# A change to a kernel

A Trainium2 kernel in raw Bass. Each change is traced through the code before it is run; then its result is given, and at the end why.

## The inputs

From the reference program:

~~~python
kernel_name = 'mk_prb_d4_jaxref_r8_b8c64a'
~~~

The reference program's inputs, by name, type and shape:

~~~text
L0_attn_x: float32 [16, 256, 128]
L0_attn_norm_weight: float32 [128]
L0_attn_Wk: float32 [64, 128]
L0_attn_Wv: float32 [128, 128]
L0_attn_Wq: float32 [64, 128]
L0_attn_eta: float32 [64]
L0_attn_Wout: float32 [128, 128]
L0_ffn_W1: float32 [512, 128]
L0_ffn_b1: float32 [512]
L0_ffn_W2: float32 [128, 512]
L0_ffn_b2: float32 [128]
L1_attn_norm_g: float32 [128]
L1_attn_norm_b: float32 [128]
L1_attn_qw: float32 [128, 128]
L1_attn_kw: float32 [128, 128]
L1_attn_vw: float32 [128, 128]
L1_attn_ow: float32 [128, 128]
L1_attn_ob: float32 [128]
L1_attn_ffn_norm_g: float32 [128]
L1_attn_ffn_norm_b: float32 [128]
L1_attn_w1: float32 [256, 128]
L1_attn_b1: float32 [256]
L1_attn_w2: float32 [128, 256]
L1_attn_b2: float32 [128]
L1_ffn_gate_w: float32 [128, 4]
L1_ffn_gate_b: float32 [4]
L1_ffn_dp_w1: float32 [128, 64]
L1_ffn_dp_b1: float32 [64]
L1_ffn_dp_w2: float32 [64, 1]
L1_ffn_dp_b2: float32 [1]
L1_ffn_ew1: float32 [4, 128, 256]
L1_ffn_eb1: float32 [4, 256]
L1_ffn_ew2: float32 [4, 256, 128]
L1_ffn_eb2: float32 [4, 128]
L2_attn_mem_W: float32 [128, 128]
L2_attn_mem_b: float32 [128]
L2_attn_P: float32 [10, 128]
L2_attn_Wi: float32 [128, 128]
L2_attn_bi: float32 [128]
L2_attn_Wl1: float32 [128, 128]
L2_attn_bl1: float32 [128]
L2_attn_Wl2: float32 [128, 128]
L2_attn_bl2: float32 [128]
L2_attn_Wo: float32 [128, 128]
L2_attn_bo: float32 [128]
L2_attn_fgate: float32 [1]
L2_attn_lrate: float32 [1]
L2_attn_Wg: float32 [128, 256]
L2_attn_bg: float32 [128]
L2_attn_W1: float32 [512, 128]
L2_attn_b1: float32 [512]
L2_attn_W2: float32 [128, 512]
L2_attn_b2: float32 [128]
L2_attn_g1: float32 [128]
L2_attn_be1: float32 [128]
L2_attn_g2: float32 [128]
L2_attn_be2: float32 [128]
L2_attn_g3: float32 [128]
L2_attn_be3: float32 [128]
L2_ffn_gate: float32 [128, 8]
L2_ffn_W1: float32 [8, 128, 512]
L2_ffn_b1: float32 [8, 512]
L2_ffn_W2: float32 [8, 512, 128]
L2_ffn_b2: float32 [8, 128]
L2_ffn_Ws1: float32 [128, 512]
L2_ffn_bs1: float32 [512]
L2_ffn_Ws2: float32 [512, 128]
L2_ffn_bs2: float32 [128]
L3_attn_w_qkv: float32 [384, 128]
L3_attn_b_qkv: float32 [384]
L3_attn_w_out: float32 [128, 128]
L3_attn_b_out: float32 [128]
L3_ffn_w1: float32 [8, 128, 512]
L3_ffn_b1: float32 [8, 512]
L3_ffn_w2: float32 [8, 512, 128]
L3_ffn_b2: float32 [8, 128]
L3_ffn_gate_w: float32 [128, 8]
L3_ffn_gate_b: float32 [8]
~~~

## The kernel

This version passes the check below. Parts that the changes do not touch are left out, as marked.

~~~python
import itertools
from collections import namedtuple
from contextlib import ExitStack
import numpy as np
import concourse.bass as bass
from concourse import mybir
ALU = mybir.AluOpType
ACT = mybir.ActivationFunctionType
F32 = mybir.dt.float32
I32 = mybir.dt.int32
BF16 = mybir.dt.bfloat16
AX = mybir.AxisListType.X
T = 4096
NB, S = 16, 256
TW = 512
NT = T // TW
# ... lines 17 to 23 left out
WEIGHTS = [
    ("wi", 128), ("wl1", 128), ("wl2", 128), ("memT", 128), ("wo2", 128), ("wg", 256),
    ("w21", 512), ("w22", 512), ("ws1", 512), ("ws2", 512), ("pT", 10),
    ("qkv", 384), ("w3o", 128), ("b2r", 128),
]
BIASES = [
# ... lines 30 to 35 left out
    ("bqkv", 3), ("bo3", 1), ("m3b1", 32), ("gb3", 8), ("bv3", 128),
]
CONSTS = [
    ("gin", 8), ("ident", 128), ("gout", 8), ("one", 128), ("mean", 128), ("blk", 128), ("hid", 16),
# ... lines 40 to 54 left out
def constants():
# ... lines 56 to 60 left out
    c["blk"] = (p[:, None] // C == p[None, :] // C)
# ... lines 62 to 100 left out
        self.sem, self.base = sem, base
# ... lines 102 to 104 left out
def program(nc, xT, early, wts, bia, con, m1, m2, m3, outT):
    with ExitStack() as ctx:
# ... lines 107 to 126 left out
        BIG = [sb(f"big{i}", [128, T]) for i in range(4)] + [KE[:, 0, :], KE[:, 1, :]]
# ... lines 128 to 132 left out
        TMP = sb("tmp", [128, 9, TW])
        G3T = sb("g3", [128, 768])
        SM = sb("sm", [128, 680])
        PS = ctx.enter_context(nc.psum_tensor("ps", [128, 8, 512], F32))
        def W(n, a=0, b=None):
            if n in EAT:
                o, w = EAT[n]
                return MW[:, 2048 + o + a:2048 + o + (w if b is None else b)]
            o, w = WAT[n]
            return WT[:, o + a:o + (w if b is None else b)]
        def B(n, a=0, b=None):
            o, w = BAT[n]
            return BI[:, o + a:o + (w if b is None else b)]
        def K(n, a=0, b=None):
            if n in EAT:
                return W(n, a, b)
            o, w = CAT[n]
            return CO[:, o + a:o + (w if b is None else b)]
# ... lines 151 to 159 left out
        def mm(e, out, lhsT, rhs, start=True, stop=True):
            return e.matmul(out, lhsT, rhs, start=start, stop=stop)
# ... lines 162 to 164 left out
        def act(e, out, in_, f, scale=1.0, bias=None, **kw):
            if f == ACT.Copy:
                return e.activation(out, in_, f, scale=scale, **kw)
            return e.activation(out, in_, f, bias=0.0 if bias is None else bias,
                                scale=scale, **kw)
# ... lines 170 to 183 left out
        def sl(t):
            return slice(t * TW, (t + 1) * TW)
# ... lines 186 to 212 left out
        VT, X, XN, XR, KB, EK, Q, U8 = BIG
# ... lines 214 to 249 left out
        def ln_act(e, q):
            act(e, rooted[:, q.i:q.i + 1], K(q.eps), ACT.Sqrt)
            for s in range(NT + 3):
# ... lines 253 to 258 left out
                if 0 < s <= NT:
                    t = s - 1
                    e.wait_ge(ln_cols, NT * q.i + t + 1)
                    act(e, rst(t), PS[:, 2 + t % 2, 0:4], ACT.Sqrt, bias=K(q.eps)).then_inc(ln_sqrt, 1)
                if s > 2 and q.be is not None:
                    t = s - 3
                    e.wait_ge(ln_norm, NT * q.i + t + 1)
                    act(e, q.dst[:, sl(t)], q.dst[:, sl(t)], ACT.Identity, bias=B(q.be)).then_inc(ln_beta, 1)
# ... lines 267 to 317 left out
        def first_norm_act(e):
            e.wait_ge(n0_eps, 1)
            for s in range(NT + 1):
# ... lines 321 to 325 left out
                if s > 0:
                    t = s - 1
                    e.wait_ge(ln_cols, t + 1)
                    act(e, rst2(t)[:, 0:4], PS[:, 2 + t % 2, 0:4], ACT.Sqrt, bias=K("eps5")).then_inc(n0_sqrt, 1)
                    act(e, rst2(t)[:, 4:8], PS[:, 2 + t % 2, 0:4], ACT.Sqrt, scale=1.0 + 1e-6, bias=eps11).then_inc(n0_sqrt, 1)
                if s in (4, 5):
                    e.wait_ge(s_e, 16)
                    act(e, TMP[:, 3 + s, :], W("f1" if s == 4 else "f2"), ACT.Abs, accum_out=qs[:, s - 4:s - 3]).then_inc(tq_sum, 1)
# ... lines 334 to 357 left out
        def quant_round_dve(e, dn, n, j):
            ts(e, W(n), W(n), qs[:, 4 + j:5 + j], 1.0, MU, MN).then_inc(dv, 1); e.wait_ge(dv, dn.up())
            ts(e, W(n), W(n), -1.0, RND, MX, AD).then_inc(dv, 1); e.wait_ge(dv, dn.up())
            ts(e, W(n), W(n), -RND, None, AD).then_inc(dv, 1); dn.up()
# ... lines 362 to 382 left out
        def ffn_act(e, h0, t0, nh, func, b1, a=0, b=NT):
            for g in range(a * nh, b * nh):
                e.wait_ge(ff_h, h0 + g + 1)
                act(e, TMP[:, g % 4, :], PS[:, g % 3, :], func, bias=b1(g % nh)).then_inc(ff_act, 1)
        def ffn_dve(e, t0, x0, bias, dst, a, b=None, tiles=range(NT)):
            for t in tiles:
                e.wait_ge(ff_o, t0 + t + 1)
                stt(e, dst[:, sl(t)], PS[:, 4 + t % 2, :], bias, a[:, sl(t)], AD, AD).then_inc(ff_fin, 1)
# ... lines 391 to 398 left out
        def kqv_pe(e):
            for t in range(NT):
                if t > 1:
                    e.wait_ge(*kq_kphi(t - 1))
                mm(e, PS[:, t % 2, :], W("wk"), XR[:, sl(t)]).then_inc(kq_k.sem, 1)
                if t > 1:
                    e.wait_ge(*kq_qphi(t - 1))
                mm(e, PS[:, 2 + t % 2, :], W("wq"), XR[:, sl(t)]).then_inc(kq_q.sem, 1)
                if t > 1:
                    e.wait_ge(*kq_vc(t - 1))
                mm(e, PS[:, 4 + t % 2, :], W("wv"), XR[:, sl(t)]).then_inc(kq_v.sem, 1)
# ... lines 410 to 469 left out
        def chunk_pe(e, c):
# ... lines 471 to 477 left out
            mm(e, PS[:, 6, 0:128], cv(XR, c), W("wv"))
# ... lines 479 to 482 left out
        def spread_pe(e, g):
# ... lines 484 to 486 left out
            mm(e, PS[:, 7, 0:128], K("blk"), E2.rearrange("p k c s -> p (k c s)")).then_inc(tb_rep.sem, 1)
        def squares_pe(e, g):
            e.wait_ge(*tb_e5(g + 1))
            mm(e, PS[:, 7, :], K("blk"), E5.rearrange("p c t s -> p (c t s)")).then_inc(tb_vv.sem, 1)
        def first_pe(e):
            for g in range(NC + 2):
                for c in chunks(g)[:1]:
                    chunk_pe(e, c)
                if g < NC:
# ... lines 496 to 498 left out
                    mm(e, PS[:, g % 3, :], W("f1", 128 * j, 128 * j + 128), BIG[2][:, sl(t)]).then_inc(f0_h.sem, 1)
                if g > 1:
# ... lines 501 to 504 left out
                    p = mm(e, PS[:, 3 + t % 2, :], W("f2", 128 * j, 128 * j + 128), HID[:, (g - 2) % 4, :], start=(j == 0), stop=(j == 3))
# ... lines 506 to 513 left out
        def first_act(e):
            for g in range(NC):
                e.wait_ge(*f0_h(g + 1))
                act(e, HID[:, g % 4, :], PS[:, g % 3, :], ACT.Relu, bias=B("f1b", g % 4, g % 4 + 1)).then_inc(f0_act.sem, 1)
                for c in chunks(g):
                    e.wait_ge(*tb_tok(c + 1))
                    act(e, VTOK[:, c, :], PS[:, 6, 0:128], ACT.Identity, accum_out=VS[:, c:c + 1]).then_inc(tb_tokc.sem, 1)
                    act(e, EKT[:, c, :], PS[:, 6, 128:192], ACT.Identity, accum_out=EKS[:, c:c + 1]).then_inc(tb_tokc.sem, 1)
# ... lines 522 to 690 left out
        def scan_pe(e):
            cross_pe(e, 1)
            for c in range(NC):
                if c:
# ... lines 695 to 714 left out
                    mm(e, PS[:, 7, 0:96], K("blk"), exA, start=True, stop=False)
                    e.wait_ge(*sc_ex(c))
                    mm(e, PS[:, 7, 0:96].rearrange("p (j x) -> p j x", x=12)[:, :, 0:9], K("blk"), ex, start=False, stop=True).then_inc(sc_exp.sem, 1)
# ... lines 718 to 733 left out
        def scan_act(e):
            for c in range(NC):
                if c:
# ... lines 737 to 744 left out
                    for a in range(5):
                        scaled_act(e, a)
                        if a == 2:
                            e.wait_ge(*sc_dd(c))
                            act(e, exA[:, 0:92:13], one8r, ACT.Identity, scale=x10[:, 9:10]).then_inc(sc_dg.sem, 1)
                    scaled_weights_act(e, c)
                for t in range(C):
                    e.wait_ge(*sc_z(8 * c + t + 1))
                    a = act(e, Wst[:, t:t + 1], zv, ACT.Sqrt, scale=-1.0, bias=D[:, t, 9:10] if t else None)
# ... lines 754 to 762 left out
                    act(e, Pv, Wst[:, t:t + 1], ACT.Sqrt, scale=D[:, t, t:t + 1], bias=A_[:, 0, 0:1]).then_inc(sc_r.sem, 1)
# ... lines 764 to 771 left out
        def scaled_weights_act(e, c):
# ... lines 773 to 775 left out
            act(e, wcr, wc, ACT.Identity, scale=rR).then_inc(sc_vwr.sem, 1)
            e.wait_ge(*sc_vw(c))
            act(e, vwr, vw, ACT.Identity, scale=rR).then_inc(sc_vwr.sem, 1)
        def scaled_act(e, a):
            act(e, Mst[:, a, :], Mst[:, a, :], ACT.Identity, scale=Rc[:, a:a + 1]).then_inc(sc_scl.sem, 1)
# ... lines 781 to 891 left out
        def cross_dve(e, c, hf):
            if hf == 0:
                e.wait_ge(*sc_cross(c))
            tt(e, XMK[c % 2][:, 256 * hf:256 * hf + 256].rearrange("p (k n) -> p k n", k=2), PS[:, 0, 256 * hf:256 * hf + 256].rearrange("p (k n) -> p k n", k=2),
               K("blk").rearrange("p (k n) -> p k n", k=1).broadcast_to((128, 2, 128)), MU).then_inc(sc_xm.sem, 1)
# ... lines 897 to 955 left out
        def mo_pe(e):
            for s in range(NA + 2):
# ... lines 958 to 970 left out
                if 0 < s <= NA:
# ... lines 972 to 975 left out
                    mm(e, PS[:, 2 + a % 2, 0:128], TMP[:, a % 2, 0:128], W("wout")).then_inc(mo_fold.sem, 1)
# ... lines 977 to 1004 left out
        def gnorm_dev_act(e, i):
            e.wait_ge(gn_var, i + 1)
            act(e, gsc[:, 0:16], gsc[:, 0:16], ACT.Sqrt, bias=K("eps5")).then_inc(gn_sd, 1)
        def gnorm_rows_act(e, i, src, dst, rows):
            e.wait_ge(gn_ab, i + 1)
            for n in rows:
                act(e, dst[:, n * S:(n + 1) * S], src[:, n * S:(n + 1) * S], ACT.Identity,
                    scale=gsc[:, n:n + 1], bias=gsc[:, 16 + n:17 + n])
# ... lines 1013 to 1045 left out
        def qk_pe(e):
            for s in range(NU + 2):
                if s < NU:
# ... lines 1049 to 1051 left out
                    mm(e, PS[:, s % 3, :], W("k1" if s % 2 else "q1"), XG[:, sl(s // 2)]).then_inc(qk_ps.sem, 1)
# ... lines 1053 to 1112 left out
        def ret_vk_pe(e, n):
# ... lines 1114 to 1116 left out
            mm(e, PS[:, 4, 0:128], XG[:, c0:c0 + 128], W("v1"))
            mm(e, PS[:, 4, 128:256], XG[:, c0 + 128:c0 + 256], W("v1"))
# ... lines 1119 to 1123 left out
        def ret_out_pe(e, n):
# ... lines 1125 to 1127 left out
            mm(e, PS[:, 7, 0:256], W("o1"), YT[n % 2]).then_inc(re_o.sem, 1)
# ... lines 1129 to 1173 left out
        def ret_km_act(e, n):
# ... lines 1175 to 1177 left out
            for r in range(4):
                act(e, KM[i][:, r, :], KF[:, c0:c0 + S], ACT.Identity, scale=K("rm", r, r + 1)).then_inc(re_km.sem, 1)
# ... lines 1180 to 1209 left out
        def ret_sbd_dve(e, n):
# ... lines 1211 to 1213 left out
            tt(e, SBD[n % 2], PS[:, 4, 384:512], K("blk"), MU).then_inc(re_sbd.sem, 1)
# ... lines 1215 to 1245 left out
        def logits_dve(e, dn, i, n, bias, dst, bank=0):
            e.wait_ge(lg_ps, i)
            if bias is None:
                cp(e, dst[:, 0:32 * n], PS[:, bank, 0:32 * n]).then_inc(dv, 1); e.wait_ge(dv, dn.up())
            else:
                tt(e, r3(dst, n), r3(PS[:, bank, :], n),
                   bias.rearrange("p (b e) -> p b e", b=1).broadcast_to((128, 32, n)), AD).then_inc(dv, 1)
# ... lines 1253 to 1269 left out
        def gate1_hidden_pe(e, s):
            if s > 1:
                e.wait_ge(g1_act, s - 1)
            mm(e, PS[0:64, 1 + s % 2, :], W("dw1"), XN1[:, sl(s)]).then_inc(g1_h, 1)
        def gate1_ent_pe(e, t):
            e.wait_ge(g1_act, t + 1)
            for j in range(4):
                p = mm(e, PS[:, 7, 4 * t + j:4 * t + j + 1], TMP[0:64, t % 3, 128 * j:128 * j + 128], W("dw2")[0:64, :])
            p.then_inc(g1_ent, 1)
        def gate1_logits_pe(e, blocks):
            for k in blocks:
                p = mm(e, PS[:, 3, 4 * k:4 * k + 4], XN1[:, 128 * k:128 * k + 128], W("gw1"))
# ... lines 1282 to 1304 left out
        def gate1_hidden_act(e, t):
# ... lines 1306 to 1308 left out
            act(e, TMP[0:64, t % 3, :], PS[0:64, 1 + t % 2, :], ACT.Relu, bias=B("db1")[0:64, :]).then_inc(g1_act, 1)
# ... lines 1310 to 1317 left out
        def norm2_act(e):
# ... lines 1319 to 1323 left out
            act(e, ab, ab, ACT.Ln, bias=K("one")[:, 0:1]).then_inc(g1_ln, 1)
# ... lines 1325 to 1409 left out
        def de_act_(e):
            for u in range(DU):
# ... lines 1412 to 1416 left out
                for j in range(2):
                    g = 2 * u + j
                    e.wait_ge(*de_h(g + 1))
                    act(e, TMP[:, g % 4, :], PS[:, g % 3, :], ACT.Relu, bias=B("eb1", 2 * x + j, 2 * x + j + 1)).then_inc(de_act.sem, 1)
# ... lines 1421 to 1441 left out
        XN, XT, X1, H1, H2, KN, DG = BIG[1], BIG[2], BIG[3], BIG[4], BIG[5], BIG[6], BIG[7]
# ... lines 1443 to 1447 left out
        def xturn_pe(e, i, norm, banks, w):
            for f in range(FILLS):
# ... lines 1450 to 1455 left out
                for k in range(k0, k1):
                    p = mm(e, PS[:, banks[f % 3], 136 * (k - k0):136 * (k - k0) + 136], XN[:, 128 * k:128 * k + 128], w)
# ... lines 1458 to 1629 left out
        def tails_pe(e):
            e.wait_ge(xt_cv, 5)
            e.wait_ge(xt_ca, 6)
            for q_ in range(4):
                for j in range(4):
                    n0 = 256 * (4 * q_ + j) + 96
                    p = tr(e, PS[0:32, 3 + q_, 128 * j:128 * j + 128], XN[:, n0:n0 + 32])
# ... lines 1637 to 1641 left out
        def win_pe(e):
            for s in range(32 + 3):
                if s < 32:
# ... lines 1645 to 1647 left out
                    mm(e, PS[:, s % 3, 0:nk], XN[:, q0:q0 + 128], XN[:, q0 + 128 - nk:q0 + 128]).then_inc(wn_s.sem, 1)
# ... lines 1649 to 1669 left out
        def win_act(e):
            for s in range(32 + 2):
                if s < 32:
                    sc_ = TMP[:, s % 6, 0:wk(s)]
                    e.wait_ge(*wn_neg(s + 1))
                    act(e, sc_, sc_, ACT.Exp, bias=wm[:, s:s + 1], accum_out=wz[:, s:s + 1]).then_inc(wn_exp.sem, 1)
# ... lines 1676 to 1681 left out
        def win_dve(e, dn):
            e.wait_ge(*tk_tc(1))
            e.wait_ge(*tk_bc(1))
            for s in range(32 + 3):
# ... lines 1686 to 1706 left out
                if s > 2:
# ... lines 1708 to 1710 left out
                    tt(e, X1[:, q0:q0 + 128], PS[:, 3 + k % 3, 256:384], XN[:, q0:q0 + 128], AD).then_inc(wn_x.sem, 1)
# ... lines 1712 to 1718 left out
        def kun(u):
            return (XN[:, sl(u)], KN[:, sl(u)], TW) if u < NT else (W("pT"), pkn, 10)
# ... lines 1721 to 1780 left out
        def mem_pe(e):
            for s in range(NT + 4):
                if s <= NT:
# ... lines 1784 to 1786 left out
                    mm(e, PS[:, s % 2, 0:n], W("wi"), kn_).then_inc(me_kp.sem, 1)
                if 0 < s <= NT + 1:
# ... lines 1789 to 1793 left out
                    mm(e, PS[:, 2 + u % 2, 0:n], W("wl1"), TMP[:, u % 6, 0:n]).then_inc(me_h1.sem, 1)
                if 1 < s <= NT + 2:
# ... lines 1796 to 1800 left out
                    mm(e, PS[:, 4 + u % 2, 0:n], W("wl2"), TMP[:, 6 + u % 3, 0:n]).then_inc(me_h2.sem, 1)
                if s > 2:
# ... lines 1803 to 1807 left out
                    mm(e, PS[:, 6 + u % 2, 0:n], W("memT"), h2).then_inc(me_pr.sem, 1)
        def mem_act(e):
            for s in range(NT + 3):
                if s <= NT:
# ... lines 1812 to 1815 left out
                    act(e, TMP[:, s % 6, 0:n], PS[:, s % 2, 0:n], ACT.Identity, bias=B("bi")).then_inc(me_kpc.sem, 1)
                if 0 < s <= NT + 1:
# ... lines 1818 to 1822 left out
                    act(e, TMP[:, 6 + u % 3, 0:n], PS[:, 2 + u % 2, 0:n], ACT.Silu, bias=B("bl1")).then_inc(me_h1c.sem, 1)
                if s > 1:
# ... lines 1825 to 1827 left out
                    act(e, h2, PS[:, 4 + u % 2, 0:n], ACT.Silu, bias=B("bl2")).then_inc(me_h2c.sem, 1)
# ... lines 1829 to 1866 left out
        def grad_dve(e, dn):
# ... lines 1868 to 1871 left out
            stt(e, wnew, W("memT"), gsx[:, 1:2], wnew, MU, AD).then_inc(gr_new.sem, 1)
# ... lines 1873 to 1877 left out
        def gate_pe(e):
            e.wait_ge(*gr_new(1))
            for s in range(NT + 2):
# ... lines 1881 to 1884 left out
                if 0 < s <= NT:
# ... lines 1886 to 1889 left out
                    mm(e, PS[:, 2 + t % 2, :], W("wo2"), TMP[:, t % 3, :]).then_inc(mg_o.sem, 1)
                if s > 1:
# ... lines 1892 to 1895 left out
                    mm(e, PS[:, 4 + t % 2, :], W("wg", 0, 128), X1[:, sl(t)], stop=False)
                    mm(e, PS[:, 4 + t % 2, :], W("wg", 128, 256), MO[:, sl(t)], start=False).then_inc(mg_g.sem, 1)
        def gate_act(e):
            for s in range(NT + 2):
                if s < NT:
# ... lines 1901 to 1903 left out
                    act(e, TMP[:, s % 3, :], PS[:, s % 2, :], ACT.Identity, bias=B("memb")).then_inc(mg_mc.sem, 1)
                if 0 < s <= NT:
                    t = s - 1
                    e.wait_ge(*mg_o(t + 1))
                    act(e, MO[:, sl(t)], PS[:, 2 + t % 2, :], ACT.Identity, bias=B("bo2")).then_inc(mg_oc.sem, 1)
                if s > 1:
# ... lines 1910 to 1913 left out
                    act(e, TMP[:, 3 + t % 3, :], PS[:, 4 + t % 2, :], ACT.Sigmoid, bias=B("bg")).then_inc(mg_gc.sem, 1)
# ... lines 1915 to 1972 left out
                        e.wait_ge(*ex_act(g - 2))
                    mm(e, PS[:, g % 3, :], MW[:, 512 * x + 128 * j:512 * x + 128 * j + 128], TMP[:, 4 + x % 2, :]).then_inc(ex_h.sem, 1)
                    if j == 1 and x + 1 < 8:
                        ex_turn_pe(e, x + 1)
                    if j == 3 and x:
                        ex_back_pe(e, x - 1)
                if g > 1:
                    x, j = (g - 2) // 4, (g - 2) % 4
                    e.wait_ge(*ex_act(g - 1))
                    if j == 0 and x > 1:
                        e.wait_ge(*ex_y(x - 1))
                    p = mm(e, PS[:, 4 + x % 2, :], MW[:, 4096 + 512 * x + 128 * j:4096 + 512 * x + 128 * j + 128],
                           TMP[:, (g - 2) % 4, :], start=(j == 0), stop=(j == 3))
                    if j == 3:
                        p.then_inc(ex_o.sem, 1)
            ex_back_pe(e, 7)
        def routed_pe(e):
            e.wait_ge(s_a, 16)
            for k in range(8):
                if k > 1:
                    e.wait_ge(*ex_add(k - 1))
                quad(e, PS[:, 6 + k % 2, :], lambda q: BIG[6][:, 512 * k + 128 * q:512 * k + 128 * q + 128]).then_inc(ex_at.sem, 1)
        def ex_copy_act(e, x):
            e.wait_ge(*ex_t(x + 1))
            act(e, TMP[:, 4 + x % 2, :], PS[:, 3, :], ACT.Copy).then_inc(ex_xc.sem, 1)
        def ex_out_act(e, x):
            e.wait_ge(*ex_o(x + 1))
            if x > 1:
                e.wait_ge(*ex_b(x - 1))
            act(e, TMP[:, 6 + x % 2, :], PS[:, 4 + x % 2, :], ACT.Identity, bias=B("m2b2", x, x + 1)).then_inc(ex_y.sem, 1)
        def experts_act(e):
            ex_copy_act(e, 0)
            for g in range(32):
                x, j = g // 4, g % 4
                e.wait_ge(*ex_h(g + 1))
                act(e, TMP[:, g % 4, :], PS[:, g % 3, :], ACT.Gelu_apprx_tanh,
                    bias=B("m2b1", g, g + 1)).then_inc(ex_act.sem, 1)
                if j == 1:
                    if x:
                        ex_out_act(e, x - 1)
                    if x + 1 < 8:
                        ex_copy_act(e, x + 1)
            ex_out_act(e, 7)
        def experts_dve(e):
            for x in range(8):
                e.wait_ge(*ex_b(x + 1))
                for q in range(4):
                    ts(e, YO[x][:, 128 * q:128 * q + 128], PS[:, 6 + x % 2, 128 * q:128 * q + 128],
                       gx(x)[:, 136 * q + 128 + x:136 * q + 129 + x], None, MU).then_inc(ex_ts.sem, 1)
        def routed_dve(e):
            for k in range(8):
                e.wait_ge(*ex_at(k + 1))
                tt(e, X1_[:, sl(k)], X1_[:, sl(k)], PS[:, 6 + k % 2, :], AD).then_inc(ex_add.sem, 1)
        def experts_pool(e):
            e.wait_ge(s_z, 16)
            for x in range(8):
                if x:
                    e.wait_ge(s_s[x - 1], 64)
                e.wait_ge(*ex_ts(4 * x + 4))
                for q in range(4):
                    c = 4 * x + q
                    e.indirect_dma_start(d_acc, bass.IndirectOffsetOnAxis(ap=IX[:, c:c + 1], axis=0),
                                         YO[x][:, 128 * q:128 * q + 128], None, compute_op=AD).then_inc(s_s[x], 16)
        def experts_sp(e):
            e.wait_ge(s_s[7], 64)
            e.dma_start(BIG[6][:, :].rearrange("p (b d) -> p b d", b=32),
                        d_acc.rearrange("(b p) d -> p b d", p=128)).then_inc(s_a, 16)
        t1_ix, t1_cnt = signals("vector", 1, 1)
        t1_tot, = signals("tensor", 1)
        XU = BIG[5]
        XU3 = XU[:, :].rearrange("p (b d) -> p b d", b=32)
        m32 = small(32)
        SCR = BIG[7][:, 3072:4096]
        nt, e1, e2 = SCR[:, 0:8], SCR[:, 8:16], SCR[:, 16:24]
        expf, oh, ohT = SCR[:, 32:72], SCR[:, 80:400].rearrange("p (i e) -> p i e", e=8), SCR[:, 400:440]
        b1t = SCR[:, 440:600].rearrange("p (i j) -> p i j", j=4)
# ... lines 2049 to 2054 stand in the diff
        def top1_act(e):
            xturn_act(e, 1, (4, 5, 6), XU, R[0], 0, 128)
            softmax_act(e, 2, 8)
        def top1_dve(e, dn):
            xturn_dve(e, 1, (4, 5, 6), XU, R[0], 0, 128)
            tt(e, r3(R[0], 8), r3(R[0], 8), b32(B("gb3")), AD).then_inc(dv, 1); e.wait_ge(dv, dn.up())
            softmax_dve(e, dn, 2, 8)
            m, p3 = m32, r3(R[0], 8)
            red(e, m, p3, MX).then_inc(dv, 1); e.wait_ge(dv, dn.up())
            tt(e, p3, p3, bc(m, 8), ALU.is_equal).then_inc(dv, 1); e.wait_ge(dv, dn.up())
            tt(e, p3, p3, K("desc").rearrange("p (b e) -> p b e", b=1).broadcast_to((128, 32, 8)), MU).then_inc(dv, 1)
            e.wait_ge(dv, dn.up())
            red(e, m, p3, MX).then_inc(dv, 1); e.wait_ge(dv, dn.up())
            tt(e, p3, p3, bc(m, 8), ALU.is_equal).then_inc(tk_in, 1); e.wait_ge(tk_in, 1)
            red(e, cnt8, R[0].rearrange("p (b e) -> p e b", e=8)).then_inc(t1_cnt.sem, 1)
            e.wait_ge(*t1_tot(1))
            ts(e, e1, PS[:, 1, 0:8], 127.0, None, AD).then_inc(dv, 1); e.wait_ge(dv, dn.up())
            cp(e, nt.bitcast(I32), e1).then_inc(dv, 1); e.wait_ge(dv, dn.up())
            ts(e, e1.bitcast(I32), nt.bitcast(I32), 7, None, ALU.arith_shift_right).then_inc(dv, 1); e.wait_ge(dv, dn.up())
            cp(e, nt, e1.bitcast(I32)).then_inc(dv, 1); e.wait_ge(dv, dn.up())
            cp(e, e1, nt).then_inc(dv, 1); e.wait_ge(dv, dn.up())
            x, y = e1, e2
            for sh in (1, 2, 4):
                cp(e, y[:, 0:sh], x[:, 0:sh]).then_inc(dv, 1); e.wait_ge(dv, dn.up())
                tt(e, y[:, sh:8], x[:, sh:8], x[:, 0:8 - sh], AD).then_inc(dv, 1); e.wait_ge(dv, dn.up())
                x, y = y, x
            pre, tot = R[1], R[2]
            prefix_dve(e, dn, 1, pre, tot)
            tt(e, y, x, nt, SU).then_inc(dv, 1); e.wait_ge(dv, dn.up())
            ts(e, y, y, 128.0, None, MU).then_inc(dv, 1); e.wait_ge(dv, dn.up())
            tt(e, r3(pre, 8), r3(pre, 8), b32(y), AD).then_inc(dv, 1); e.wait_ge(dv, dn.up())
            tt(e, pre, pre, R[0], MU).then_inc(dv, 1); e.wait_ge(dv, dn.up())
            red(e, m, r3(pre, 8)).then_inc(dv, 1); e.wait_ge(dv, dn.up())
            cp(e, IXP, m).then_inc(t1_ix.sem, 1)
            tt(e, oh, *outer(K("i40"), 40, x, 8), ALU.is_ge).then_inc(dv, 1); e.wait_ge(dv, dn.up())
            red(e, expf, oh).then_inc(dv, 1); e.wait_ge(dv, dn.up())
            ts(e, expf, expf, 7.0, None, MN).then_inc(dv, 1); e.wait_ge(dv, dn.up())
            cp(e, EXI, expf).then_inc(dv, 1); e.wait_ge(dv, dn.up())
            tt(e, oh, *outer(expf, 40, K("i40", 0, 8), 8), ALU.is_equal).then_inc(dv, 1); e.wait_ge(dv, dn.up())
            ts(e, ohT, expf, K("pcol"), None, ALU.is_equal).then_inc(dv, 1); e.wait_ge(dv, dn.up())
            pr4 = TMP[:, 0:3, :].rearrange("p a n -> p (a n)")[:, 0:1280].rearrange("p (i j e) -> p i j e", j=4, e=8)
            tt(e, pr4, oh.rearrange("p i (j e) -> p i j e", j=1).broadcast_to((128, 40, 4, 8)),
               B("m3b1").rearrange("p (i e j) -> p i j e", i=1, e=8).broadcast_to((128, 40, 4, 8)), MU).then_inc(dv, 1)
            e.wait_ge(dv, dn.up())
            red(e, b1t, pr4).then_inc(dv, 1); e.wait_ge(dv, dn.up())
        def top1_pool(e):
            e.wait_ge(*t1_ix(1))
            e.wait_ge(xt_ca, 12)
            e.wait_ge(xt_cv, 10)
            e.wait_ge(s_zx, 16)
            for k in range(32):
                e.indirect_dma_start(d_xs, bass.IndirectOffsetOnAxis(ap=IXP[:, k:k + 1], axis=0),
                                     XU3[:, k, :], None).then_inc(s_sx, 16)
        QF3, KF3, VF = BIG[2], BIG[3], BIG[4]
        VF3 = VF[:, :].rearrange("p (b d) -> p b d", b=32)
# ... lines 2110 to 2140 stand in the diff
                   B("bv3").rearrange("p (b d) -> p b d", b=1).broadcast_to((128, 4, 128)), AD).then_inc(l3_vc.sem, 1)
        EN = BIG[6]
        esum, et = small(8), small(2)
        en_sq, en_rt = signals("scalar", 8, 8)
# ... lines 2145 to 2150 stand in the diff
            e.wait_ge(*l3_qc(NT))
            for s in range(NT + 1):
                if s < NT:
                    if s > 2:
                        e.wait_ge(*en_ps(s - 2))
                    act(e, TMP[:, 3 + s % 3, :], QF3[:, sl(s)], ACT.Square).then_inc(en_sq.sem, 1)
                if s:
                    t = s - 1
                    e.wait_ge(*en_ps(t + 1))
                    act(e, EN[:, sl(t)], PS[:, 2 + t % 2, :], ACT.Sqrt, accum_out=esum[:, t:t + 1]).then_inc(en_rt.sem, 1)
        def energy_dve(e):
            e.wait_ge(*en_rt(NT))
            red(e, et[:, 0:1], esum).then_inc(en_sum.sem, 1)
# ... lines 2164 to 2169 stand in the diff
            return buf[:, 2048 * i:2048 * i + 2048].bitcast(BF16).rearrange("p (h n) -> p h n", h=16)
        bufs = [(half(BIG[5], 0), half(BIG[5], 1)), (half(BIG[1], 0), half(BIG[1], 1)), (half(MW, 2), half(MW, 3))]
        def rows(n):
            return 64 * (n % 4 in (1, 2))
        def qk_set(n):
            return bufs[(2 * (n // 4) + n % 4 // 2) % 3]
        PTT = [BIG[6][:, 512 * i:512 * i + 512].rearrange("p (a n) -> p a n", a=2) for i in range(8)]
        AT = BIG[7]
        PTT += [AT[:, 3072 + 512 * i:3584 + 512 * i].rearrange("p (a n) -> p a n", a=2) for i in range(2)]
        PQ = [[AT[:, 768 * i + 384 * j:768 * i + 384 * j + 384].bitcast(BF16).rearrange("p (a n) -> p a n", a=3)
               for j in range(2)] for i in range(2)]
        V32 = [TMP[:, 5 + 2 * i:7 + 2 * i, :].rearrange("p a (h d) -> p a h d", d=32) for i in range(2)]
        RES = AT[:, 1536:1792]
        M3 = [AT[:, 2368 + 128 * i:2496 + 128 * i].bitcast(BF16) for i in range(2)]
        MXB = [AT[:, 2080 + 48 * i:2128 + 48 * i].bitcast(BF16).rearrange("p (a k h) -> p a k h", a=2, h=16) for i in range(2)]
        MX_ = [AT[:, 1856 + 32 * i:1888 + 32 * i].rearrange("p (a h) -> p a h", a=2) for i in range(2)]
        MXR = AT[:, 2048:2080].rearrange("p (a h) -> p a h", a=2)
        IDB = AT[:, 1792:1856].bitcast(BF16)
        ZR = AT[:, 1920:1952]
        CX, CT = TMP[:, 2, 0:256], TMP[:, 2, 256:512]
        def head(h):
            return 4 * (h % 4) + h // 4
        YG = MW[:, 0:4096].rearrange("p (b d) -> p b d", b=32)
        XSA, XSB = BIG[6], BIG[7][:, 2048:3072]
        ONES = float(np.array([0x3F803F80], np.uint32).view(np.float32)[0])
        xs3 = d_xs.rearrange("(i p) d -> p i d", p=128)
        ys3 = d_ys.rearrange("(i p) d -> p i d", p=128)
        NI = 40
        retire()
        e3_t, e3_h, e3_y = signals("tensor", 40, 40, 40)
        e3_x, e3_ra = signals("scalar", 40, 120)
        e3_rv, e3_o, e3_one, e3_zero, e3_w = signals("vector", 40, 40, 2, 2, 40)
        def tile(i):
            return XSA[:, 128 * i:128 * i + 128] if i < 32 else XSB[:, 128 * (i - 32):128 * (i - 31)]
        def group(g):
            return (XSA[:, 1024 * g:1024 * g + 1024] if g < 4 else XSB).rearrange("p (i d) -> p i d", i=8)
        def e3_sp(e):
            e.wait_ge(s_sx, 512)
            e.wait_ge(stage_end, 3 * 16)
            for g in range(5):
                e.dma_start(group(g), xs3[:, 8 * g:8 * g + 8, :]).then_inc(s_lx[g], 16)
        def e3_store_sp(e):
            for g in range(5):
                e.wait_ge(*e3_o(8 * g + 8))
                e.dma_start(ys3[:, 8 * g:8 * g + 8, :], group(g)).then_inc(s_wy, 16)
        def e3_pe(e):
            e.wait_ge(s_m3, 16)
            for s in range(NI + 2):
                if s < NI:
                    e.wait_ge(s_lx[s // 8], 16)
                    if s > 1:
                        e.wait_ge(*e3_x(s - 1))
                    tr(e, PS[:, s % 2, 0:128], tile(s)).then_inc(e3_t.sem, 1)
                if 0 < s <= NI:
                    i = s - 1
                    if i > 1:
                        e.wait_ge(*e3_ra(3 * (i - 1)))
                        e.wait_ge(*e3_rv(i - 1))
                    e.wait_ge(*e3_x(i + 1))
                    e.wait_ge(*e3_w(i + 1))
                    for j in range(4):
                        p = mm(e, PS[:, 2 + i % 2, 128 * j:128 * j + 128], TMP[:, 1 + 3 * (i % 2), 128 * j:128 * j + 128], TMP[:, 0, 128 * (i % 2):128 * (i % 2) + 128])
                    p.then_inc(e3_h.sem, 1)
                if s > 1:
                    i = s - 2
                    o = PS[:, 4 + i % 2, 0:128]
                    if i > 1:
                        e.wait_ge(*e3_o(i - 1))
                    x = e.value_load(EXI[0:1, i:i + 1], min_val=0, max_val=7)
                    e.matmul(o, ohT[:, i:i + 1].broadcast_to((128, 128)), W("b2r"), start=True, stop=False)
                    e.wait_ge(*e3_ra(3 * i + 3))
                    e.wait_ge(*e3_rv(i + 1))
                    for j in range(4):
                        p = e.matmul(o, TMP[:, 2 + i % 2, 128 * j:128 * j + 128], MW[:, bass.ds(x * 512 + (4096 + 128 * j), 128)],
                                     start=False, stop=(j == 3))
                    p.then_inc(e3_y.sem, 1)
        def e3_act(e):
            for s in range(NI + 1):
# ... lines 2248 to 2252 left out
                if s > 0:
# ... lines 2254 to 2257 left out
                    for j in range(3):
                        act(e, TMP[:, 2 + i % 2, 128 * j:128 * j + 128], PS[:, 2 + i % 2, 128 * j:128 * j + 128], ACT.Relu,
                            bias=b1t[:, i, j:j + 1]).then_inc(e3_ra.sem, 1)
# ... lines 2261 to 2295 left out
        def build_pool(e, gn, n):
            i = n % 2
            for j, src in ((0, QF3), (1, KF3)):
# ... lines 2299 to 2415 left out
        def out_pe(e, n):
# ... lines 2417 to 2421 left out
            mm(e, PS[:, 5, 0:256], W("w3o"), CT, start=True, stop=False)
# ... lines 2423 to 2522 left out
        block = ctx.enter_context(nc.Block())
        def f1_(j):
            return W("f1", 128 * j, 128 * j + 128)
        def f2_(j):
            return W("f2", 128 * j, 128 * j + 128)
        @block.sync
        def _(e):
            loads(e)
            tables_sp(e)
            scan_sp(e)
            e.wait_ge(stage_end, 3 * 4)
            e.dma_start(WT[:, :], wts).then_inc(s_w, 16)
            e.wait_ge(*de_o(DU))
            e.dma_start(MW[:, :], m2).then_inc(s_m2, 16)
            e.wait_ge(stage_end, 3 * 10)
            topk_sp(e)
            fetch_sp(e)
            experts_sp(e)
            e.wait_ge(ff_o, 3 * NT)
            e.dma_start(MW[:, :], m3).then_inc(s_m3, 16)
            e3_sp(e)
            for n in range(4):
                parts_sp(e, n)
                set_sp(e, n)
            parts_sp(e, 4)
            e3_store_sp(e)
            e.wait_ge(stage_end, 3 * 17)
            attend_sp(e)
        @block.tensor
        def _(e):
            st = Count()
            loaded(e)
            first_norm_pe(e)
            barrier(e, st.up())
            e.wait_ge(s_e, 16)
            kqv_pe(e)
            barrier(e, st.up())
            first_pe(e)
            barrier(e, st.up())
            scan_pe(e)
            barrier(e, st.up())
            mo_pe(e)
            ln_pe(e, LN1, lambda t: mo_add(2 * t + 2))
            norm1_pe(e)
            barrier(e, st.up())
            qk_pe(e)
            barrier(e, st.up())
            ret_pe(e)
            barrier(e, st.up())
            norm2_pe(e)
            barrier(e, st.up())
            ffn_pe(e, 0, 0, 2, XG, lambda j: W("w11", 128 * j, 128 * j + 128), lambda j: W("w12", 128 * j, 128 * j + 128))
            barrier(e, st.up())
            de_pe(e)
            ln_pe(e, LN2, lambda t: de_add(3 * NT + t + 1))
            topk_pe(e)
            barrier(e, st.up())
            win_pe(e)
            barrier(e, st.up())
            listed(e)
            pairs_pe(e)
            ln_pe(e, LNA)
            barrier(e, st.up())
            kn_pe(e)
            barrier(e, st.up())
            mem_pe(e)
            barrier(e, st.up())
            grad_pe(e)
            barrier(e, st.up())
            gate_pe(e)
            ln_pe(e, LNB, lambda t: mg_x(t + 1))
            ffn_pe(e, 16, 8, 4, DG, lambda j: W("w21", 128 * j, 128 * j + 128), lambda j: W("w22", 128 * j, 128 * j + 128), LNB)
            ln_pe(e, LNC, lambda t: (ff_fin, NT + t + 1))
            experts_pe(e)
            ffn_pe(e, 48, 16, 4, XN, lambda j: W("ws1", 128 * j, 128 * j + 128), lambda j: W("ws2", 128 * j, 128 * j + 128))
# ... lines 2598 to 2605 stand in the diff
            attend_pe(e)
        @block.scalar
        def _(e):
            st = Count()
            loaded(e)
            first_norm_act(e)
            barrier(e, st.up())
            kqv_act(e)
            barrier(e, st.up())
            first_act(e)
            barrier(e, st.up())
            scan_act(e)
            barrier(e, st.up())
            mo_act(e)
            ln_act(e, LN1)
            norm1_act(e)
            barrier(e, st.up())
            qk_act(e)
            barrier(e, st.up())
            ret_act(e)
            barrier(e, st.up())
            norm2_act(e)
            barrier(e, st.up())
            ffn_act(e, 0, 0, 2, ACT.Silu, lambda j: B("b11", j, j + 1), 0, 6)
            weights1_act(e)
            ffn_act(e, 0, 0, 2, ACT.Silu, lambda j: B("b11", j, j + 1), 6, 8)
            barrier(e, st.up())
            de_act_(e)
            ln_act(e, LN2)
            topk_act(e)
            barrier(e, st.up())
            win_act(e)
            barrier(e, st.up())
            listed(e)
            pairs_act(e)
            ln_act(e, LNA)
            barrier(e, st.up())
            kn_act(e)
            barrier(e, st.up())
            mem_act(e)
            barrier(e, st.up())
            grad_act(e)
            barrier(e, st.up())
            gate_act(e)
            ln_act(e, LNB)
            ffn_act(e, 16, 8, 4, ACT.Silu, lambda j: B("b21", j, j + 1))
            ln_act(e, LNC)
            experts_act(e)
# ... lines 2654 to 2661 stand in the diff
            attend_act(e)
        @block.vector
        def _(e):
            st, dn = Count(), Count()
            loaded(e)
            first_norm_dve(e, dn)
            barrier(e, st.up())
            kqv_dve(e, dn)
            barrier(e, st.up())
            first_dve(e, dn)
            barrier(e, st.up())
            scan_dve(e, dn)
            barrier(e, st.up())
            mo_dve(e)
            e.wait_ge(*mo_add(NB))
            ln_dve(e, LN1)
            norm1_dve(e, dn)
            barrier(e, st.up())
            qk_dve(e)
            barrier(e, st.up())
            ret_dve(e)
            barrier(e, st.up())
            norm2_dve(e, dn)
            barrier(e, st.up())
            count1_dve(e, dn)
            ffn_dve(e, 0, 0, B("b12"), X1_, X1_, XA, range(0, 6))
            weights1_dve(e, dn)
            ffn_dve(e, 0, 0, B("b12"), X1_, X1_, XA, range(6, 8))
            barrier(e, st.up())
            de_dve(e)
            ln_dve(e, LN2)
            topk_dve(e, dn)
            barrier(e, st.up())
            win_dve(e, dn)
            barrier(e, st.up())
            listed(e)
            ln_dve(e, LNA)
            barrier(e, st.up())
            kn_dve(e, dn)
            barrier(e, st.up())
            list_dve(e)
            e.wait_ge(*tk_ix(8))
            mem_dve(e)
            barrier(e, st.up())
            grad_dve(e, dn)
            barrier(e, st.up())
            gate_dve(e)
            e.wait_ge(*mg_x(NT))
            fetch_dve(e)
            ln_dve(e, LNB)
            ffn_dve(e, 8, 8, B("b22"), H1, DG)
            ln_dve(e, LNC)
            experts_dve(e)
            ffn_dve(e, 16, 16, B("bs2"), X1_, X1_, H1)
# ... lines 2716 to 2722 stand in the diff
            barrier(e, st.up())
            attend_dve(e, dn)
        @block.gpsimd
        def _(e):
            gn = Count()
            loaded(e)
            e.wait_ge(stage_end, 3 * 3)
            scan_pool(e)
            e.wait_ge(stage_end, 3 * 6)
            ret_pool(e)
            e.wait_ge(stage_end, 3 * 11)
            places_pool(e, gn)
            e.wait_ge(ln_norm, NT * LNB.i + NT)
            fetch_pool(e)
            experts_pool(e)
            top1_pool(e)
            e.wait_ge(stage_end, 3 * 16)
            attend_pool(e, gn)
def kernel(**inp):
    import concourse.bacc as bacc
    from concourse.bass_utils import run_bass_kernel_spmd as run
    f = {k: np.asarray(v) for k, v in inp.items()}
    def pad(a):
        out = np.zeros((128, a.shape[1]), np.float32)
        out[:a.shape[0]] = a
        return out
    def blocks(a):
        n = a.shape[0] // 128
        return a.reshape(n, 128, a.shape[1]).transpose(1, 0, 2).reshape(128, -1)
    def col(a):
        return a.reshape(-1, 128).T
    def row(a):
        return np.broadcast_to(a.reshape(1, -1), (128, a.size))
    L0, L1, L2, L3 = "L0_attn_", "L1_attn_", "L2_attn_", "L3_attn_"
    w = dict(
        wk=np.concatenate([f[L0 + "Wk"].T] * 2, 1), wq=np.concatenate([f[L0 + "Wq"].T] * 2, 1), wv=f[L0 + "Wv"].T,
        wout=f[L0 + "Wout"].T, f1=f["L0_ffn_W1"].T, f2=blocks(f["L0_ffn_W2"].T),
        q1=f[L1 + "qw"].T, k1=f[L1 + "kw"].T, v1=f[L1 + "vw"].T, o1=f[L1 + "ow"].T, w11=f[L1 + "w1"].T,
        w12=blocks(f[L1 + "w2"].T), gw1=f["L1_ffn_gate_w"], dw1=f["L1_ffn_dp_w1"], dw2=pad(f["L1_ffn_dp_w2"]),
        wi=f[L2 + "Wi"].T, wl1=f[L2 + "Wl1"].T, wl2=f[L2 + "Wl2"].T, memT=f[L2 + "mem_W"].T, wo2=f[L2 + "Wo"].T,
        wg=blocks(f[L2 + "Wg"].T), w21=f[L2 + "W1"].T, w22=blocks(f[L2 + "W2"].T), gw2=f["L2_ffn_gate"],
        ws1=f["L2_ffn_Ws1"], ws2=blocks(f["L2_ffn_Ws2"]), pT=f[L2 + "P"].T,
        qkv=f[L3 + "w_qkv"].T, w3o=f[L3 + "w_out"].T, gw3=f["L3_ffn_gate_w"],
        b2r=pad(f["L3_ffn_b2"]))
    b = dict(
        nw=col(f[L0 + "norm_weight"]), eta=np.concatenate([f[L0 + "eta"]] * 2).reshape(128, 1),
        f1b=col(f["L0_ffn_b1"]), f2b=col(f["L0_ffn_b2"]),
        g1=col(f[L1 + "norm_g"]), b1n=col(f[L1 + "norm_b"]), ob1=col(f[L1 + "ob"]), fg1=col(f[L1 + "ffn_norm_g"]),
        fb1=col(f[L1 + "ffn_norm_b"]), b11=col(f[L1 + "b1"]), b12=col(f[L1 + "b2"]),
        gb1=row(f["L1_ffn_gate_b"]), db1=pad(f["L1_ffn_dp_b1"].reshape(-1, 1)), db2=row(f["L1_ffn_dp_b2"]),
        eb1=col(f["L1_ffn_eb1"].reshape(-1)), eb2=col(f["L1_ffn_eb2"].reshape(-1)),
        memb=col(f[L2 + "mem_b"]), bi=col(f[L2 + "bi"]), bl1=col(f[L2 + "bl1"]), bl2=col(f[L2 + "bl2"]),
        bo2=col(f[L2 + "bo"]), fgate=row(f[L2 + "fgate"]), lrate=row(f[L2 + "lrate"]), bg=col(f[L2 + "bg"]),
        b21=col(f[L2 + "b1"]), b22=col(f[L2 + "b2"]), g21=col(f[L2 + "g1"]), be21=col(f[L2 + "be1"]),
        g22=col(f[L2 + "g2"]), be22=col(f[L2 + "be2"]), g23=col(f[L2 + "g3"]), be23=col(f[L2 + "be3"]),
        m2b1=col(f["L2_ffn_b1"].reshape(-1)), m2b2=col(f["L2_ffn_b2"].reshape(-1)), bs1=col(f["L2_ffn_bs1"]),
        bs2=col(f["L2_ffn_bs2"]),
        bqkv=col(f[L3 + "b_qkv"]), bo3=col(f[L3 + "b_out"]), m3b1=col(f["L3_ffn_b1"].reshape(-1)),
        gb3=row(f["L3_ffn_gate_b"]), bv3=row(f[L3 + "b_qkv"][256:384]))
    def moe(w1, w2):
        e = w1.shape[0]
        return np.concatenate([w1.transpose(1, 0, 2).reshape(128, -1),
                               w2.reshape(e, -1, 128, 128).transpose(2, 0, 1, 3).reshape(128, -1)], 1)
    c = dict(constants(), gin=w["gw2"], gout=w["gw3"])
    arrays = {
        "xT": f["L0_attn_x"].reshape(NB, NC, C, 128).transpose(3, 1, 0, 2).reshape(128, T),
        "early": np.concatenate([w[n] for n, _ in EARLY] + [c[n] for n, _ in ECONSTS], 1),
        "wts": np.concatenate([w[n] for n, _ in WEIGHTS], 1),
        "bia": np.concatenate([b[n] for n, _ in BIASES], 1),
        "con": np.concatenate([c[n] for n, _ in CONSTS], 1),
        "m1": moe(f["L1_ffn_ew1"], f["L1_ffn_ew2"]),
        "m2": moe(f["L2_ffn_W1"], f["L2_ffn_W2"]),
        "m3": moe(f["L3_ffn_w1"], f["L3_ffn_w2"]),
    }
    arrays = {k: np.ascontiguousarray(v, dtype=np.float32) for k, v in arrays.items()}
# ... lines 2798 to 2803 left out
~~~

## The check

Each version is built for the chip and then run in the instruction-level simulator with its race detector on. The run must end, and the outputs must be finite and agree with the reference within bounds. A version can fail by a data race, a semaphore race, a deadlock, NaN or inf, wrong values, a read of memory that it has not written, or a refusal by the build. The simulator fills memory that was never written with NaN and refuses most reads of bytes that still belong to an earlier tile.

## Change 1, to the kernel above

~~~diff
--- before.py
+++ after.py
@@ -2049,6 +2049,7 @@
         EXI, IXP = SCR[:, 600:640].bitcast(I32), IX
         def top1_pe(e):
             xturn_pe(e, 1, LN3, (4, 5, 6), GOUT)
+            queries3_pe(e, 0, 5)
             e.wait_ge(*t1_cnt(1))
             mm(e, PS[:, 1, 0:8], K("one"), cnt8).then_inc(t1_tot.sem, 1)
             prefix_pe(e, 1, R[0])
@@ -2110,31 +2111,33 @@
         l3_q, l3_k, l3_v = signals("tensor", 8, 8, 8)
         l3_qc, l3_kc = signals("scalar", 8, 8)
         l3_vc, = signals("vector", 8)
-        def qkv_pe(e):
+        QB = (2, 3, 7)
+        def queries3_pe(e, a, b):
+            for t in range(a, b):
+                if t > 2:
+                    e.wait_ge(*l3_qc(t - 2))
+                mm(e, PS[:, QB[t % 3], :], W("qkv", 0, 128), XN[:, sl(t)]).then_inc(l3_q.sem, 1)
+        def keys3_pe(e):
             for t in range(NT):
-                if t > 1:
-                    e.wait_ge(*l3_qc(t - 1))
-                mm(e, PS[:, 2 + t % 2, :], W("qkv", 0, 128), XN[:, sl(t)]).then_inc(l3_q.sem, 1)
                 if t > 1:
                     e.wait_ge(*l3_kc(t - 1))
                 mm(e, PS[:, 4 + t % 2, :], W("qkv", 128, 256), XN[:, sl(t)]).then_inc(l3_k.sem, 1)
+        def values3_pe(e):
             for t in range(NT):
-                e.wait_ge(*en_sq(t + 1))
-                if t > 1:
-                    e.wait_ge(*en_rt(t - 1))
-                mm(e, PS[:, 2 + t % 2, :], K("blk"), TMP[:, 3 + t % 3, :]).then_inc(en_ps.sem, 1)
                 if t > 1:
                     e.wait_ge(*l3_vc(t - 1))
                 for j in range(4):
                     p = mm(e, PS[:, 6 + t % 2, 128 * j:128 * j + 128], XN[:, 512 * t + 128 * j:512 * t + 128 * j + 128], W("qkv", 256, 384))
                 p.then_inc(l3_v.sem, 1)
-        def qkv_act(e):
+        def queries3_act(e):
             for t in range(NT):
                 e.wait_ge(*l3_q(t + 1))
-                act(e, QF3[:, sl(t)], PS[:, 2 + t % 2, :], ACT.Identity, bias=B("bqkv", 0, 1)).then_inc(l3_qc.sem, 1)
+                act(e, QF3[:, sl(t)], PS[:, QB[t % 3], :], ACT.Identity, bias=B("bqkv", 0, 1)).then_inc(l3_qc.sem, 1)
+        def keys3_act(e):
+            for t in range(NT):
                 e.wait_ge(*l3_k(t + 1))
                 act(e, KF3[:, sl(t)], PS[:, 4 + t % 2, :], ACT.Identity, bias=B("bqkv", 1, 2)).then_inc(l3_kc.sem, 1)
-        def qkv_dve(e):
+        def values3_dve(e):
             for t in range(NT):
                 e.wait_ge(*l3_v(t + 1))
                 tt(e, VF3[:, 4 * t:4 * t + 4, :], PS[:, 6 + t % 2, :].rearrange("p (b d) -> p b d", b=4),
@@ -2145,6 +2148,12 @@
         en_ps, en_tot = signals("tensor", 8, 1)
         en_sum, en_thr = signals("vector", 1, 1)
         def energy_pe(e):
+            for t in range(NT):
+                e.wait_ge(*en_sq(t + 1))
+                if t > 1:
+                    e.wait_ge(*en_rt(t - 1))
+                mm(e, PS[:, 2 + t % 2, :], K("blk"), TMP[:, 3 + t % 3, :]).then_inc(en_ps.sem, 1)
+        def energy_sum_pe(e):
             e.wait_ge(*en_sum(1))
             mm(e, PS[:, 1, 0:1], K("one"), et[:, 0:1]).then_inc(en_tot.sem, 1)
         def energy_act(e):
@@ -2164,6 +2173,7 @@
             e.wait_ge(*en_tot(1))
             ts(e, et[:, 1:2], PS[:, 1, 0:1], 0.1 / (128.0 * T), None, MU).then_inc(en_thr.sem, 1)
             e.wait_ge(*en_thr(1))
+            e.wait_ge(*l3_kc(NT))
             stt(e, KF3[:, :], EN[:, :], et[:, 1:2], KF3[:, :], ALU.is_gt, MU)
         ISQ = float(np.float32(1.0) / np.sqrt(np.float32(8.0)))
         def half(buf, i):
@@ -2598,8 +2608,11 @@
             routed_pe(e)
             ln_pe(e, LN3, lambda t: ex_add(t + 1))
             top1_pe(e)
-            qkv_pe(e)
+            queries3_pe(e, 5, NT)
             energy_pe(e)
+            keys3_pe(e)
+            values3_pe(e)
+            energy_sum_pe(e)
             barrier(e, st.up())
             e3_pe(e)
             barrier(e, st.up())
@@ -2654,8 +2667,9 @@
             ffn_act(e, 48, 16, 4, ACT.Gelu_apprx_tanh, lambda j: B("bs1", j, j + 1))
             ln_act(e, LN3)
             top1_act(e)
-            qkv_act(e)
+            queries3_act(e)
             energy_act(e)
+            keys3_act(e)
             barrier(e, st.up())
             e3_act(e)
             barrier(e, st.up())
@@ -2716,7 +2730,7 @@
             routed_dve(e)
             ln_dve(e, LN3)
             top1_dve(e, dn)
-            qkv_dve(e)
+            values3_dve(e)
             energy_dve(e)
             barrier(e, st.up())
             e3_dve(e)
~~~

### Trace

1. Hunks in order:
- `top1_pe`: `queries3_pe(e, 0, 5)` between `xturn_pe` and `t1_cnt`.
- `qkv_*` split: queries in banks `QB = (2, 3, 7)`, keys in 4/5, values in 6/7; semaphores `l3_q`, `l3_qc`, `l3_k`, `l3_kc`, `l3_v`, `l3_vc`. The values loop loses the energy matmul.
- `energy_pe` becomes the `blk` matmul loop (banks 2/3, TMP 3..5); the old body becomes `energy_sum_pe` (bank 1).
- `energy_dve`: new `l3_kc(NT)` wait before the masking `stt`.
- PE calls: queries 5..7, energy, keys, values, energy sum. ACT calls: queries, energy, keys. DVE calls: values, energy.

2. Could the five early queries deadlock? Trips 0, 1, 2 write banks 2, 3, 7 without waiting. Trip 3 waits `l3_qc(1)` and trip 4 waits `l3_qc(2)`. Those increments come from `queries3_act`, which follows `top1_act`, that is `xturn_act` and `softmax_act`. The softmax needs DVE's `xturn_dve`, the bias add and `softmax_dve`. The first printed DVE wait on later PE work is `e.wait_ge(*t1_tot(1))`, after `t1_cnt`. All turning matmuls are issued before the queries. So ACT reaches query 1 without PE passing trip 3, and the chain runs forward.

3. Are the query slots protected? The guard is `l3_qc(t - 2)` with three banks. Trip 3 reuses bank 2, last read by evacuation 0, which raises the count to 1: the wait is for 1. Trip 4 reuses bank 3 after count 2. Trip 5, in the second call, reuses bank 7 after count 3. Trip 7 waits for 5, and evacuation 4 freed bank 3. ACT waits `l3_q(t + 1)` and reads `QB[t % 3]`, the same bank. The totals are 8 and 8, matching `signals(..., 8, ...)`. The split at 5 keeps `t` global, so no count repeats.

4. Who last used banks 2, 3 and 7 before trips 0 to 2? `ln_act` reads `PS[:, 2 + t % 2, 0:4]` and increments `ln_sqrt`; normalization follows it. `xturn_pe` must consume all 4096 columns of XN before the queries are issued; its waits are left out, but its own reads of tile 7 require that normalization. `routed_dve` read bank 7 and incremented `ex_add`, and `LN3` is given `ex_add(t + 1)` per tile. The turning itself uses `(4, 5, 6)`. The early queries therefore follow those users, and their XN operand is the one the turn has just read.

5. Does the work after the early queries on PE collide with unread query banks? The total goes to bank 1, which is disjoint. `prefix_pe(e, 1, R[0])` is left out. Before the change, PE went straight from it to queries into banks 2 and 3, with no printed wait on `prefix_dve`; if it had left results for DVE in those banks, that code would already conflict there. Its exact banks remain unseen, including whether it touches bank 7, so a small uncertainty stays.

6. Is QF3 overwritten too soon? `QF3` is `BIG[2]`, now written from the end of the softmax instead of after the counts and prefix. In that interval the printed DVE lines touch, constants, biases and PSUM aside, `R[0]`, `m32` and `cnt8`, later `R[1]`, `R[2]`, `IXP`, SCR in `BIG[7]` and TMP 0..2. Pool reads `XU3`, which is `BIG[5]`. The expert scatters finished through `s_s[7]`, then `s_a`, which PE awaited in `routed_pe`. The LN3 source was consumed before the turn ended. No printed line reads `BIG[2]` in the widened interval.

7. Energy loop. `energy_act` starts with `l3_qc(NT)`, so all eight queries are out of banks 2, 3 and 7 before `en_sq` reaches 1. PE waits `en_sq(1)` before writing bank 2. At t=2 it waits `en_rt(1)`, releasing bank 2; at t=7 it waits `en_rt(6)`, releasing bank 3. ACT at s=3 waits `en_ps(1)` before reusing TMP 3. ACT issues squares 0 and 1 before its first `en_ps` wait, so both sides advance. TMP 3..5 avoids DVE's `pr4` in TMP 0..2.

8. Keys now follow energy. Bank 4 at t=0 was read by the turn's evacuations: DVE's precede `t1_cnt`, which PE has awaited, and ACT's precede `en_sq`. At t=2 the wait `l3_kc(1)` frees bank 4; at t=7 `l3_kc(6)` frees bank 5. ACT reaches `keys3_act` after `en_rt(8)`, which needs only `energy_pe`, already issued before the keys. No cycle appears.

9. Values lose `en_sq` and `en_rt` waits together with the matmul that needed them. Bank 6 at t=0 follows the turn as above. Bank 7 at t=1 last held query 5, evacuated before `l3_qc(8)` and hence before `en_sq(1)`. Later trips wait `l3_vc(t - 1)`, and DVE waits `l3_v(t + 1)` on the same `6 + t % 2`.

10. Sum and mask. DVE finishes values, waits `en_rt(8)`, reduces `esum` and increments `en_sum`. PE, past values, waits `en_sum(1)` and writes bank 1; DVE's old read of bank 1 is earlier in its own chain. DVE then reads after `en_tot(1)`. Previously `en_rt(8)` implied that ACT had written the keys; after reordering it does not. Does the `stt` on KF3 then race with `keys3_act`? The added `e.wait_ge(*l3_kc(NT))` asks for 8, the full count, which closes it. The Trainium skill's Vector page warns that a same-engine read after write needs a semaphore; `en_thr(1)` remains before the scalar use.

11. Semaphores and names. `queries3_pe` and `QB` are defined after `top1_pe`'s text but before the Block calls it, so the lookup succeeds. Between the `t1_*` and `l3_*` allocations no `retire()` is printed; it comes before the e3 signals. Barrier counts stay unchanged. Operands keep their float32 shapes, and each matmul output spans one bank of 512, as the Trainium skill's PSUM page requires.

12. Weighing: no fault follows from the printed lines. The riskiest new access is DVE's masking read of KF3, closed by `l3_kc(NT)`; next is the early use of banks 2, 3 and 7 beside the unprinted prefix. A pass is forecast.

Verdict before the run: it passes the check (chance of passing: 87 in 100).

### Result

The version passed the check. It also gave the right result on a Trainium2 chip.

## Why change 1 passed

A near version deadlocked:

~~~text
DeadlockException: Deadlock detected!
simulate(): machine quiescent with 59 timeline(s) still parked — deadlock:
  core 0 I-16491: parked on SemWait { wait: SyncWait { sync_type: semaphore, id: 137, ant_name: Some("tensor_1"), wait_mode: sem_ge_imm, wait_value: Some(88), wait_reg: None }, receive_overhead_ns: 8 }
  core 0 I-185: parked on SemWait { wait: SyncWait { sync_type: semaphore, id: 100, ant_name: Some("stage_end"), wait_mode: sem_ge_imm, wait_value: Some(48), wait_reg: None }, receive_overhead_ns: 0 }
[cut]
~~~

From that version to this one:

~~~diff
--- before.py
+++ after.py
@@ -2050,4 +2050,5 @@
         def top1_pe(e):
             xturn_pe(e, 1, LN3, (4, 5, 6), GOUT)
+            queries3_pe(e, 0, 5)
             e.wait_ge(*t1_cnt(1))
             mm(e, PS[:, 1, 0:8], K("one"), cnt8).then_inc(t1_tot.sem, 1)
~~~

The easiest break is query coverage across two call sites. PE's later call is `queries3_pe(e, 5, NT)`, which issues only queries 5, 6 and 7. Its first trip waits `l3_qc(t - 2)`, that is `l3_qc(3)`. `queries3_act` begins at t = 0 with `e.wait_ge(*l3_q(t + 1))`. The line that supplies the earlier queries is `queries3_pe(e, 0, 5)` in `top1_pe`: five there and three later make the eight that `signals("tensor", 8, 8, 8)` declares.

The near version differs by that line alone. PE then waits for a third evacuation before issuing any query, while ACT waits for a first query before evacuating any. Neither can move, so later stages cannot be reached. The message agrees: a timeline is parked on `tensor_1` at 88, likely ACT's first `l3_q` wait, and another on `stage_end` at 48, which matches the printed `3 * 16` waits behind the stalled barrier. The message does not name the pair. The rule is from the code: both engines wait on counts only the other can raise.

With the line, trips 0 to 2 need no wait, and trips 3 and 4 wait for `l3_qc(1)` and `l3_qc(2)`, which ACT reaches after `top1_act`. The reordered key write is separately covered by `e.wait_ge(*l3_kc(NT))`; its absence was not run.

The trace in hindsight. The forecast was right. Steps 2 and 3 decided it: the early trips can run, and the split at 5 yields eight queries with matching banks. They do not spell out that the later call alone would block at `l3_qc(3)`. Step 11 is false in "each matmul output spans one bank of 512": each values matmul writes 128 columns, four to a bank, and the energy sum writes one. The other recounted waits and banks hold. Step 5 rested on the left-out `prefix_pe`, steps 2 and 4 on the left-out waits of the turn, and step 6 on unseen lines; the pass settles for the simulator that no conflict was reported there, and the chip run gave the right result.

To carry over. When a loop shared by producer and consumer is split over two call sites, check that the ranges together cover every index, and that the first wait of the later part counts increments which the earlier part makes possible.
